# A change to a kernel

A Trainium2 kernel in raw Bass. Each change is traced through the code before it is run; then its result is given, and at the end why.

## The inputs

From the reference program:

~~~python
kernel_name = 'mk_gnn_ffn_d1_gnn_r8_b538a9'
_drawn_inputs = setup_inputs
def setup_inputs(seed: int=0):
    np.random.seed(seed)
    _w = jnp.asarray
    def _rec_inputs():
        import jax
        import jax.numpy as jnp
        _gk = jax.random.key(seed)
        x = -6.415e-05 + 1 * jax.random.normal(jax.random.fold_in(_gk, 1), (2500, 512), jnp.float32)
        src = jax.random.randint(jax.random.fold_in(_gk, 2), (80000,), 0, 2500, jnp.int32)
        dst = jax.random.randint(jax.random.fold_in(_gk, 3), (80000,), 0, 2500, jnp.int32)
        _o = jnp.argsort(dst, stable=True)
        src = src[_o]
        dst = dst[_o]
        return (x, src, dst)
    x, src, dst = _rec_inputs()
    def _L0_gnn_setup():
        import jax, jax.numpy as jnp
        import numpy as np
        N_NODES = 2500
        key = jax.random.key(seed)
        ks = jax.random.split(key, 6)
        d = 512
        E = 80000
        x = jax.random.normal(ks[0], (N_NODES, d), dtype=jnp.float32)
        edge_index = jax.random.randint(ks[1], (2, E), 0, N_NODES, dtype=jnp.int64)
        s = 1.0 / np.sqrt(d)
        W1 = jax.random.uniform(ks[2], (d, d), jnp.float32, -s, s)
        b1 = jax.random.uniform(ks[3], (d,), jnp.float32, -s, s)
        W2 = jax.random.uniform(ks[4], (d, d), jnp.float32, -s, s)
        b2 = jax.random.uniform(ks[5], (d,), jnp.float32, -s, s)
        return {'x': x, 'edge_index': edge_index, 'W1': W1, 'b1': b1, 'W2': W2, 'b2': b2}
    _L0_gnn_all = _L0_gnn_setup()
    _L0_gnn_in = {k: v for k, v in _L0_gnn_all.items() if k in ('W1', 'b1', 'W2', 'b2')}
    del _L0_gnn_all
    def _L0_ffn_setup():
        import jax, jax.numpy as jnp
        import numpy as np
        B, L, D, H, E, K = (8, 1024, 512, 256, 8, 2)
        SCALE = 0.02
        key = jax.random.key(seed)
        ks = jax.random.split(key, 6)
        return {'x': jax.random.normal(ks[0], (B, L, D), dtype=jnp.float32), 'Wg': jax.random.normal(ks[1], (D, E), dtype=jnp.float32) * SCALE, 'W1': jax.random.normal(ks[2], (E, D, H), dtype=jnp.float32) * SCALE, 'b1': jax.random.normal(ks[3], (E, H), dtype=jnp.float32) * SCALE, 'W2': jax.random.normal(ks[4], (E, H, D), dtype=jnp.float32) * SCALE, 'b2': jax.random.normal(ks[5], (E, D), dtype=jnp.float32) * SCALE}
    _L0_ffn_all = _L0_ffn_setup()
    _L0_ffn_in = {k: v for k, v in _L0_ffn_all.items() if k in ('Wg', 'W1', 'b1', 'W2', 'b2')}
    del _L0_ffn_all
    return {'x': x, 'src': src, 'dst': dst, 'L0_gnn_W1': _L0_gnn_in['W1'], 'L0_gnn_b1': _L0_gnn_in['b1'], 'L0_gnn_W2': _L0_gnn_in['W2'], 'L0_gnn_b2': _L0_gnn_in['b2'], 'L0_ffn_Wg': _L0_ffn_in['Wg'], 'L0_ffn_W1': _L0_ffn_in['W1'], 'L0_ffn_b1': _L0_ffn_in['b1'], 'L0_ffn_W2': _L0_ffn_in['W2'], 'L0_ffn_b2': _L0_ffn_in['b2']}
def setup_inputs(seed=0):
    import zlib
    import numpy as np
    out = dict(_drawn_inputs(seed))
    spreads = {}
    factors = {'L0_gnn_b1': 8.0, 'L0_gnn_b2': 3.601, 'L0_ffn_b1': 36.336, 'L0_ffn_b2': 6.562}
    for name, (base, spread) in spreads.items():
        noise = np.random.default_rng([zlib.crc32(name.encode()), seed]).standard_normal(out[name].shape)
        drawn = base * np.exp(spread * noise) if base else spread * noise
        out[name] = jnp.asarray(drawn.astype(out[name].dtype))
    for name, factor in factors.items():
        out[name] = (out[name] * factor).astype(out[name].dtype)
    return out
~~~

## The kernel

This version passes the check below. Parts that the changes do not touch are left out, as marked.

~~~python
from contextlib import ExitStack
import concourse.bass as bass
from concourse import mybir
F32 = mybir.dt.float32
F32R = mybir.dt.float32r
F16 = mybir.dt.float16
BF16 = mybir.dt.bfloat16
I32 = mybir.dt.int32
U32 = mybir.dt.uint32
ALU = mybir.AluOpType
ACT = mybir.ActivationFunctionType
AX = mybir.AxisListType
N, D, E = 2500, 512, 80000
P = 125
T = N // P
KC = D // 128
CH = 128
NCH = E // CH
CPP = NCH // P
W = 20
NW = N // W
MW = W * T
HW = W // 2
MH = MW // 2
KS = 4
SL = 2 * KS
FULL = 255
ROWS = 640
G = 5
GN = N // G
WG = NW // G
RING = 4
NE, H, HC = 8, 256, 2
B = 256
NB = (2 * N + NE * (B - 1)) // B
MOST = -(-N // B)
SPREAD = 8
NT = 2 * (NB + 1)
PAD = 512
SCALE = 32768.0
XB = 3
RAWS = 3
HALF = T // 4
BATCHES = ((0, 2), (2, 5), (5, 10), (10, 15), (15, 20))
ZF = 4
FLAWS_AT, ROWS_AT, FLAG_AT = 5, 7, 8
CUTS = (slice(0, 112), slice(112, P))
FAR = -1.0e4
EPS = 1e-5
ROUND = 12582912.0
EXPONENT = 255 << 23
LEAST, MOST_W = 2.0 ** -100, 2.0 ** 100
def gnn_moe(nc, x, src, dst, gW1, gb1, gW2, gb2, Wg, eW1, eb1, eW2, eb2, out):
    ctx = ExitStack()
    with ctx:
        def sem(name):
            return ctx.enter_context(nc.semaphore(name))
        def allocator(stack):
            return lambda name, shape, dt: stack.enter_context(nc.sbuf_tensor(name, shape, dt))
        edge_rows = nc.dram_tensor("edge_rows", [ROWS, 2 * CH], F32).ap()
        spans_d = nc.dram_tensor("spans_d", [2, NCH], F32).ap()
        xt_d = nc.dram_tensor("xt_d", [N, D], F32).ap()
        range_d = nc.dram_tensor("range_d", [1, 2 * NW + 1], I32).ap()
        counts_d = nc.dram_tensor("counts_d", [2, 128, T, N], BF16).ap()
# ... lines 65 to 77 left out
        sb = allocator(graph)
# ... lines 79 to 89 left out
        counts = sb("counts", [128, 2, T, GN], BF16)
        gather = ExitStack()
        slot_rows = allocator(gather)("slot_rows", [NW, SL, 2 * CH], F32)
        dst_next = allocator(gather)("dst_next", [P, 2, CPP * CH], I32)
        gather.close()
        closing = ExitStack()
        last_hi, last_lo = (allocator(closing)(n, [128, KC, GN], F32R) for n in ("last_hi", "last_lo"))
        closing.close()
        hot_key = sb("hot_key", [128, RING, SL, MH], F16)
        hot_lo = sb("hot_lo", [128, RING, SL, 128], F16)
        b1_col = sb("b1_col", [128, KC], F32)
        w1_scale = sb("w1_scale", [128, KC], F32)
        b2_row = sb("b2_row", [P, D], F32)
        key_w = sb("key_w", [128, NW, SL, 2], F16)
        lo_w = sb("lo_w", [128, NW, SL, 2], F16)
        iota_key = sb("iota_key", [128, MH], F16)
        iota_lo = sb("iota_lo", [128, 128], F16)
        win_base = sb("win_base", [128, 2, NW], F32)
        self_row = sb("self_row", [128, 255], F16)
        self_cols = sb("self_cols", [128, MW], F16)
        early = ExitStack()
        sb = allocator(early)
        x_in = sb("x_in", [P, 2 * HALF, D], F32)
        first_use = ExitStack()
        W1_size = allocator(first_use)("W1_size", [128, KC, D], F32)
        first_use.close()
        W2_raw = sb("W2_raw", [128, KC, D], F32)
        W1_sb = sb("W1_sb", [128, KC, D], F32)
        W1_most = sb("W1_most", [128, D], F32)
        w1_most = sb("w1_most", [128, KC], F32)
        w1_inverse = sb("w1_inverse", [128, KC], F32)
        xn = sb("xn", [P, 3, D], F32)
        xT = sb("xT", [128, 2, KC * P], F32)
        z = sb("z", [P, ZF, D], F32)
        stat1 = sb("stat1", [P, T, 6], F32)
        mv1 = sb("mv1", [P, T, 2], F32)
        std1 = sb("std1", [P, T], F32)
        rstd1 = sb("rstd1", [P, T], F32)
        shift1 = sb("shift1", [P, T], F32)
        dst_i = sb("dst_i", [P, CPP * CH], I32)
        src_i = sb("src_i", [P, CPP * CH], I32)
        edge_a = sb("edge_a", [P, CPP, CH], F32)
        edge_rows_sb = sb("edge_rows_sb", [P, CPP, 2, CH], F32)
        pad_rows = sb("pad_rows", [ROWS - NCH, 2 * CH], F32)
        spans = sb("spans", [P, 2, CPP], F32)
        spans_b = sb("spans_b", [NW, 2, NCH], F32)
        hit = sb("hit", [NW, 2, NCH], F32)
        chunk_up = sb("chunk_up", [NW, NCH], F32)
# ... lines 138 to 145 left out
        slot_i = sb("slot_i", [NW, 2, KS], I32)
        early.close()
        late = ExitStack()
        sb = allocator(late)
# ... lines 150 to 161 left out
        sb = allocator(ffn)
# ... lines 163 to 196 left out
        sb = allocator(route)
        before = sb("before", [P, P], F16)
# ... lines 199 to 218 left out
        ends_before = sb("ends_before", [1, NB, NE], F32)
        route.close()
        work = ExitStack()
        sb = allocator(work)
        xg = sb("xg", [128, XB, 2, D], F32)
        x_now = sb("x_now", [128, 2, D], F32)
        xT_hi, xT_lo = (sb(n, [128, KC, B], F32R) for n in ("xT_hi", "xT_lo"))
        b2_now = sb("b2_now", [128, 2, D], F32)
        parts = ExitStack()
        token_part = allocator(parts)("token_part", [P, 2 * T, 2, NT], F16)
        parts.close()
        he = sb("he", [128, HC, B], F32)
        he_hi, he_lo = (sb(n, [128, HC, B], F32R) for n in ("he_hi", "he_lo"))
        y = sb("y", [128, 2, 2, D], F32)
        work.close()
        ffn.close()
        psum = ctx.enter_context(nc.psum_tensor("psum", [128, 8, 512], F32))
        WIN, AGG, SM = 0, 2, 6
        TURNED = (WIN, WIN + 1, AGG + 2, AGG + 3)
        names = (
            "dst_in src_in next_blank next_in x_in_a x_in_b x_in_c x_in_d w1_in w2_in small_in tables spans_ready keys_ready "
            "spans_out spans_in rows_out idx_ready gathered rows_turned rows_used w1_size_ready w1_most_ready w1_turned w1_inverse_ready w1_spread w1_scaled "
            "stats_ready std_ready rstd_ready xn_ready xn_turned xn_T_ready z_done z_hi_ready z_ready z_lo_ready "
            "w2_hi_ready w_split flaws_ready flaws_done range_ready range_out range_in bounds_step bounds_ready bounds_out bounds_in "
            "gen_cleared gen_turned gen_taken gen_free gen_ready gen_win gen_half gen_split gen_stored gen_saved counts_in rest_in "
            "hot_ready win_done counts_ready counts_final agg_main agg_done relu_ready h1_hi_ready h1_split "
            "mlp2_done x2_ready std2_ready xt_ready res_in_a res_in_b res_in_c res_in_d res_sum x2_out_a x2_out_b x2_out_c x2_out_d xt_turned xt_T_ready gate_done "
            "gate_taken top_ready topi_ready dve_step act_step pool_step "
            "spare_out x2_landed route_tables chosen_ready ranked slots_known at_tile_ready parts_ready spread_ready spread_done tokens_ready "
            "shifted_ready exp_ready score_parts score_spread targets_ready "
            "ew_in_a ew_in_b ew_in_c w1_hi_ready w_hi_ready w_lo_ready eb_in b2_in_a b2_in_b xg_in_a xg_in_b xg_in_c x_now_ready turned xT_hi_ready xT_ready up_done "
            "gelu_ready he_ready down_done y0_taken y1_taken y_scaled waits_known rows_free y_out_a y_out_b").split()
        S = {n: sem(n) for n in names}
        block = ctx.enter_context(nc.Block())
        x_tiles = x.rearrange("(p t) d -> p t d", t=T)
        x_in_sems = [S["x_in_a"], S["x_in_b"], S["x_in_c"], S["x_in_d"]]
        res_in = [S["res_in_" + c] for c in "abcd"]
        x2_out = [S["x2_out_" + c] for c in "abcd"]
# ... lines 257 to 260 left out
        def stepper(eng, s):
            count = [0]
            def step(ins):
                ins.then_inc(s, 1)
                count[0] += 1
                eng.wait_ge(s, count[0])
            return step
        def counted(t):
            return WG * max(t - FLAG_AT, 0) // (T - 1 - FLAG_AT)
        def load_half(eng, n):
            for cut in CUTS:
                eng.dma_start(x_in[cut, HALF * (n % 2):HALF * (n % 2 + 1)], x_tiles[cut, HALF * n:HALF * (n + 1)]).then_inc(x_in_sems[n], 16)
        @block.sync
        def _(sp):
# ... lines 275 to 278 left out
            sp.wait_ge(S["spans_ready"], 1)
            sp.dma_start(spans_d.rearrange("a (p c) -> p a c", p=P), spans[:]).then_inc(S["spans_out"], 16)
            sp.wait_ge(S["tables"], 1)
            sp.dma_start(edge_rows[NCH:ROWS, :], pad_rows[:]).then_inc(S["rows_out"], 16)
            sp.wait_ge(S["keys_ready"], 1)
            for cut in CUTS:
                sp.dma_start(edge_rows[0:NCH, :].rearrange("(p c) e -> p (c e)", p=P)[cut],
                             edge_rows_sb[cut].rearrange("p c a e -> p (c a e)")).then_inc(S["rows_out"], 16)
            sp.wait_ge(S["spans_out"], 16)
            sp.dma_start(spans_b[:], spans_d.rearrange("(o a) c -> o a c", o=1).broadcast_to([NW, 2, NCH])).then_inc(S["spans_in"], 16)
            sp.wait_ge(S["next_blank"], 1)
            row = CPP * CH
            for n, ahead in enumerate((1, FULL)):
                sp.dma_start(dst_next[0:P - 1, n], dst[ahead:ahead + (P - 1) * row].rearrange("(p e) -> p e", e=row))\
                  .then_inc(S["next_in"], 16)
                sp.dma_start(dst_next[P - 1:P, n, 0:row - ahead], dst[ahead + (P - 1) * row:E].rearrange("(o e) -> o e", o=1))\
                  .then_inc(S["next_in"], 16)
            sp.wait_ge(S["xn_ready"], HALF)
            load_half(sp, 2)
            sp.wait_ge(S["range_ready"], 2)
# ... lines 299 to 316 left out
            def store(g, q):
                n = 4 * g + q
                rows = slice(n * P, (n + 1) * P)
                sp.wait_ge(S["xt_ready"], n + 1)
                for cut in CUTS:
                    sp.dma_start(out[rows, :][cut], x2[cut, q]).then_inc(x2_out[q], 16)
                    sp.dma_start(xt_d[rows, :][cut], xt[cut, q]).then_inc(x2_out[q], 16)
            def load_residual(g, q):
                for cut in CUTS:
                    sp.dma_start(x_res[cut, q], x[(4 * g + q) * P:(4 * g + q + 1) * P, :][cut]).then_inc(res_in[q], 16)
            def group_counts(n, g):
                return counts[:, g % 2], counts_d[n, :, :, g * GN:(g + 1) * GN]
            def load_expert(e):
                if e >= RAWS:
                    sp.wait_ge(S["w_hi_ready"], e - RAWS + 1)
                    sp.wait_ge(S["w_lo_ready"], e - RAWS + 1)
                sp.dma_start(w_raw[:, e % RAWS, 0].rearrange("p (k h) -> p k h", k=KC),
                             eW1[e].rearrange("(k p) h -> p k h", p=128)).then_inc(ew_in[e % RAWS], 16)
                sp.dma_start(w_raw[:, e % RAWS, 1].rearrange("p (k h) -> p k h", k=HC),
                             eW2[e].rearrange("(k p) h -> p k h", p=128)).then_inc(ew_in[e % RAWS], 16)
            sp.wait_ge(S["xn_ready"], 2 * HALF)
            load_half(sp, 3)
            sp.dma_start(out[N:N + PAD, :], x[0:PAD, :]).then_inc(S["spare_out"], 16)
            for it in range(G + 1):
# ... lines 341 to 353 left out
                if it < G:
                    sp.wait_ge(S["counts_ready"], WG * (it + 1))
                    with sp.If(flag > 0):
                        sp.dma_start(*group_counts(0, it)).then_inc(S["counts_in"], 16)
# ... lines 358 to 374 left out
            def load_bias(k):
                expert = sp.value_load(expert_i[0:1, k:k + 1], min_val=0, max_val=NE - 1)
                if k >= 2:
                    sp.wait_ge(S["y0_taken"], k)
                    sp.wait_ge(S["y1_taken"], k)
                sp.dma_start(b2_now[:, k % 2], eb2[bass.ds(expert, 1), :].broadcast_to([128, D])).then_inc(b2_in[k % 2], 16)
            def let_add(k):
                if k == 3:
                    sp.wait_ge(S["waits_known"], 1)
                if k >= 2:
                    sp.wait_ge(y_out[k % 2], 32 * (k // 2))
                if k in (1, 2):
                    sp.wait_ge(y_out[(k - 1) % 2], 32)
                elif k >= 3:
                    landed = sp.value_load(landed_i[0:1, k:k + 1], min_val=32, max_val=32 * NB)
                    sp.wait_ge(y_out[(k - 1) % 2], landed)
                sp.sem_inc(S["rows_free"], 1)
# ... lines 392 to 404 left out
        def _(pool):
# ... lines 406 to 434 left out
            def low_parts(a, b):
                for t in range(a, b):
                    pool.wait_ge(S["z_ready"], t + 1)
                    pool.wait_ge(S["z_hi_ready"], t + 1)
                    pool.tensor_tensor(z_lo[:, t], z[:, t % ZF], z_hi[:, t], ALU.subtract).then_inc(S["z_lo_ready"], 1)
            low_parts(0, 3)
            pool.wait_ge(S["idx_ready"], 1)
            pool.wait_ge(S["rows_out"], 48)
            for k in range(SL):
                pool.indirect_dma_start(out=slot_rows[:, k], out_offset=None, in_=edge_rows[:, :],
                                        in_offset=bass.IndirectOffsetOnAxis(ap=slot_i[:, k // KS, k % KS:k % KS + 1], axis=0),
                                        bounds_check=ROWS - 1).then_inc(S["gathered"], 16)
            low_parts(3, T)
            for k in range(KC):
# ... lines 449 to 451 left out
            def split_low(e):
                pool.wait_ge(S["w_hi_ready"], e + 1)
                pool.tensor_tensor(w1_lo[e][:], w_raw[:, e % RAWS, 0].rearrange("p (k h) -> p k h", k=KC), w1_hi[e][:].bitcast(F32), ALU.subtract)
                pool.tensor_tensor(w2_lo[e][:], w_raw[:, e % RAWS, 1].rearrange("p (k h) -> p k h", k=HC), w2_hi[e][:].bitcast(F32), ALU.subtract)\
                    .then_inc(S["w_lo_ready"], 1)
            pool.wait_ge(S["small_in"], 48)
            for g in range(G):
                for m in range(KC if g < G - 1 else 0):
                    pool.wait_ge(S["h1_hi_ready"], 4 * g + m + 1)
                    pool.tensor_tensor(h1_lo[:, m], h1[:, m], h1_hi[:, m].bitcast(F32), ALU.subtract).then_inc(S["h1_split"], 1)
                for q in range(4):
                    pool.wait_ge(res_in[q], 32 * (g + 1))
# ... lines 464 to 481 left out
            def gather(k):
                if k >= XB:
                    pool.wait_ge(S["x_now_ready"], k - XB + 1)
                for i in range(2):
                    pool.indirect_dma_start(out=xg[:, k % XB, i], out_offset=None, in_=xt_d[:, :],
                                            in_offset=bass.IndirectOffsetOnAxis(ap=token_i[:, 2 * k + i:2 * k + i + 1], axis=0)).then_inc(xg_in[k % XB], 16)
            def add_rows(k):
                pool.wait_ge(S["rows_free"], k + 1)
                for i in range(2):
                    pool.wait_ge(S["y_scaled"], 2 * k + i + 1)
                    pool.indirect_dma_start(out=out[:, :], in_=y[:, k % 2, i], in_offset=None,
                                            out_offset=bass.IndirectOffsetOnAxis(ap=target_i[:, 2 * k + i:2 * k + i + 1], axis=0),
                                            compute_op=ALU.add).then_inc(y_out[k % 2], 16)
# ... lines 495 to 505 left out
        def _(act):
            step = stepper(act, S["act_step"])
            act.dma_start(W1_sb[:], gW1.rearrange("(k p) n -> p k n", p=128)).then_inc(S["w1_in"], 16)
            for n in range(2):
                load_half(act, n)
# ... lines 511 to 513 left out
            act.wait_ge(S["w1_in"], 16)
            act.activation(W1_size[:], W1_sb[:], ACT.Abs).then_inc(S["w1_size_ready"], 1)
            act.wait_ge(S["tables"], 2)
            def roots(b):
                a, end = BATCHES[b]
                act.wait_ge(S["stats_ready"], b + 1)
                act.activation(std1[:, a:end], mv1[:, a:end, 1], ACT.Sqrt, bias=eps_t[0:P, 0:1]).then_inc(S["std_ready"], 1)
            def normal_rows(t):
                act.wait_ge(S["rstd_ready"], [t < end for _, end in BATCHES].index(True) + 1)
                if t >= 3:
                    act.wait_ge(S["xn_turned"], t - 2)
                act.activation(xn[:, t % 3], x_in[:, t % (2 * HALF)], ACT.Identity, scale=rstd1[:, t:t + 1], bias=shift1[:, t:t + 1])\
                   .then_inc(S["xn_ready"], 1)
            def normal_columns(t):
                act.wait_ge(S["xn_turned"], t + 1)
                if t >= 2:
                    act.wait_ge(S["z_done"], t - 1)
                act.activation(xT[:, t % 2], psum[:, SM + t % 2, 0:KC * P], ACT.Copy).then_inc(S["xn_T_ready"], 1)
            def split_z(t):
                act.wait_ge(S["z_done"], t + 1)
                act.activation(z_hi[:, t], psum[0:P, AGG + t % 2], ACT.Copy).then_inc(S["z_hi_ready"], 1)
                if t >= ZF:
                    act.wait_ge(S["z_lo_ready"], t - ZF + 1)
                act.activation(z[:, t % ZF], psum[0:P, AGG + t % 2], ACT.Copy).then_inc(S["z_ready"], 1)
            def take_counts(w):
                act.wait_ge(S["win_done"], w + 1)
                it, place = w // WG, W * (w % WG)
                if w % WG == 0 and it >= 2:
                    act.wait_ge(S["agg_done"], it - 1)
                act.activation(counts[:, it % 2, :, place:place + W], psum[:, WIN + w % 2, 0:MW].rearrange("p (w h) -> p h w", w=W),
                               ACT.Copy).then_inc(S["counts_ready"], 1)
            def std2(g, q):
                act.wait_ge(S["x2_ready"], 4 * g + q + 1)
                act.activation(ln2[:, q % 2, 8:9], ln2[:, q % 2, 7:8], ACT.Sqrt, bias=eps_t[0:P, 0:1]).then_inc(S["std2_ready"], 1)
            def gate_rows(g, q):
                n = 4 * g + q
                bank = WIN + q % 2 if g == G - 1 else SM if q == 2 else SM + 1
                act.wait_ge(S["xt_turned"], n + 1)
                if g >= 1:
                    act.wait_ge(S["gate_done"], n - 3)
                act.activation(gate_x[:, q], psum[:, bank, 0:KC * P], ACT.Copy).then_inc(S["xt_T_ready"], 1)
            def relu(g, m):
                if m == 0:
                    act.wait_ge(S["agg_done"], g + 1)
                    if g == 0:
                        act.wait_ge(S["w_split"], 1)
                    if g >= 1:
                        act.wait_ge(S["h1_split"], 4 * g)
                act.activation(h1[:, m], psum[:, AGG + m, 0:GN], ACT.Relu, bias=b1_col[:, m:m + 1], scale=w1_scale[:, m:m + 1])\
                   .then_inc(S["relu_ready"], 1)
            def relu_high(g, m):
                if g < G - 1 and g >= 1:
                    act.wait_ge(S["mlp2_done"], 4 * g)
                act.wait_ge(S["relu_ready"], 4 * g + m + 1)
                act.activation((last_hi if g == G - 1 else h1_hi)[:, m], h1[:, m], ACT.Copy).then_inc(S["h1_hi_ready"], 1)
            def split_high_up(e):
                act.wait_ge(ew_in[e % RAWS], 32 * (e // RAWS + 1))
                act.activation(w1_hi[e][:], w_raw[:, e % RAWS, 0].rearrange("p (k h) -> p k h", k=KC), ACT.Copy).then_inc(S["w1_hi_ready"], 1)
            def split_high_down(e):
                act.activation(w2_hi[e][:], w_raw[:, e % RAWS, 1].rearrange("p (k h) -> p k h", k=HC), ACT.Copy).then_inc(S["w_hi_ready"], 1)
            def split_high(e):
                split_high_up(e)
                split_high_down(e)
            roots(0)
            normal_rows(0)
            normal_rows(1)
            roots(1)
            normal_columns(0)
            for t in range(T):
                for b in (2, 3, 4):
                    if t + 4 == BATCHES[b][0]:
                        roots(b)
                if t + 2 < T:
                    normal_rows(t + 2)
                if t + 1 < T:
                    normal_columns(t + 1)
                split_z(t)
                for w in range(counted(t - 1), counted(t)):
                    take_counts(w)
            act.dma_start(W2_raw[:], gW2.rearrange("(k p) n -> p k n", p=128)).then_inc(S["w2_in"], 16)
            act.wait_ge(S["small_in"], 48)
            for it in range(1, G + 1):
                g = it - 2
                if 0 <= g:
                    for m in range(KC):
                        relu(g, m)
                    for m in range(KC):
                        relu_high(g, m)
                for j in range(WG):
                    if it < G:
                        take_counts(WG * it + j)
                    if it == 1 and 8 <= j < 8 + KC:
                        if j == 8:
                            act.wait_ge(S["w2_in"], 16)
                        act.activation(W2_hi[:, j - 8], W2_raw[:, j - 8], ACT.Copy).then_inc(S["w2_hi_ready"], 1)
                    for at, back, q in ((2, 1, 3), (6, 0, 0), (12, 0, 1), (17, 0, 2)):
                        if j == at and 0 <= g - back:
# ... lines 611 to 639 left out
            act.wait_ge(S["at_tile_ready"], 1)
            act.activation(token_part[:, :, 0], at_tile[:], ACT.Copy, scale=iota_p[:]).then_inc(S["parts_ready"], 1)
            def turned_high(k):
                for i in range(2):
                    act.wait_ge(S["turned"], 2 * k + i + 1)
                    act.activation(xT_hi[:, :, i * 128:(i + 1) * 128], psum[:, i].rearrange("p (c n) -> p c n", c=KC), ACT.Copy)\
                       .then_inc(S["xT_hi_ready"], 1)
            def take_block(k):
                act.wait_ge(xg_in[k % XB], 32 * (k // XB + 1))
                if k >= 1:
                    act.wait_ge(S["turned"], 2 * k)
                act.activation(x_now[:], xg[:, k % XB], ACT.Copy).then_inc(S["x_now_ready"], 1)
            take_block(0)
            turned_high(0)
# ... lines 654 to 678 left out
        def _(dve):
# ... lines 680 to 685 left out
            dve.tensor_reduce(spans[:, 1], dst_v, AX.X, ALU.max).then_inc(S["spans_ready"], 1)
            dve.wait_ge(S["w1_size_ready"], 1)
            step(dve.tensor_tensor(W1_most[:], W1_size[:, 0], W1_size[:, 1], ALU.max))
            step(dve.tensor_tensor(W1_most[:], W1_most[:], W1_size[:, 2], ALU.max))
            dve.tensor_tensor(W1_most[:], W1_most[:], W1_size[:, 3], ALU.max).then_inc(S["w1_most_ready"], 1)
            dve.wait_ge(S["src_in"], 32)
            step(dve.tensor_scalar(lo_part, src_v, 1.0 / T, 0.5 / T - 0.5, ALU.mult, ALU.add))
            step(dve.tensor_scalar(lo_part, lo_part, ROUND, ROUND, ALU.add, ALU.subtract))
            step(dve.scalar_tensor_tensor(edge_a[:], lo_part, -float(T), src_v, ALU.mult, ALU.add))
            dve.scalar_tensor_tensor(key_part, dst_v, float(T), edge_a[:], ALU.mult, ALU.add).then_inc(S["keys_ready"], 1)
            def statistics(b):
                a, end = BATCHES[b]
                for t in range(a, end):
                    dve.wait_ge(x_in_sems[t // HALF], 32)
                    ins = dve.bn_stats(stat1[:, t], x_in[:, t % (2 * HALF)])
                step(ins)
                for t in range(a, end):
                    ins = dve.bn_aggr(mv1[:, t], stat1[:, t])
                ins.then_inc(S["stats_ready"], 1)
            def scales(b):
                a, end = BATCHES[b]
                dve.wait_ge(S["std_ready"], b + 1)
                step(dve.reciprocal(rstd1[:, a:end], std1[:, a:end]))
                dve.scalar_tensor_tensor(shift1[:, a:end], mv1[:, a:end, 0], -1.0, rstd1[:, a:end], ALU.mult, ALU.mult)\
                   .then_inc(S["rstd_ready"], 1)
            def weight_scale():
                dve.wait_ge(S["w1_turned"], 1)
                step(dve.tensor_reduce(w1_most[:], psum[:, WIN].rearrange("p (m k) -> p m k", m=KC), AX.X, ALU.max))
                step(dve.tensor_scalar(w1_most[:], w1_most[:], LEAST, MOST_W, ALU.max, ALU.min))
                step(dve.tensor_scalar(w1_scale[:].bitcast(I32), w1_most[:].bitcast(I32), EXPONENT, None, ALU.bitwise_and))
                dve.tensor_scalar(w1_inverse[:].bitcast(I32), w1_scale[:].bitcast(I32), -1, 254 << 23, ALU.mult, ALU.add)\
                   .then_inc(S["w1_inverse_ready"], 1)
            def scale_weights():
                dve.wait_ge(S["w1_spread"], 1)
                for k in range(KC):
                    ins = dve.tensor_tensor(W1_sb[:, k], W1_sb[:, k], psum[:, WIN + 1], ALU.mult)
                ins.then_inc(S["w1_scaled"], 1)
            def find_windows():
                dve.wait_ge(S["tables"], 1)
                dve.wait_ge(S["spans_in"], 16)
                for a in range(2):
                    step(dve.tensor_scalar(hit[:, a], spans_b[:, 1], win_lo[:, a:a + 1], None, ALU.is_lt, ALU.add,
                                           accum_out=first[:, a:a + 1]))
                for a in range(2):
                    ins = dve.tensor_scalar(slot_i[:, a], slot_iota[:], first[:, a:a + 1], None, ALU.add)
                ins.then_inc(S["idx_ready"], 1)
                for a in range(2):
                    step(dve.tensor_scalar(hit[:, a], spans_b[:, 0], win_hi[:, a:a + 1], None, ALU.is_le, ALU.add,
                                           accum_out=last[:, a:a + 1]))
                step(dve.scalar_tensor_tensor(flaw[:, 0:2], first[:], float(KS), last[:], ALU.add, ALU.is_lt))
                dve.wait_ge(S["next_in"], 64)
                for n, op in enumerate((ALU.is_gt, ALU.is_equal)):
                    step(dve.tensor_tensor(edge_a[:].rearrange("p c e -> p (c e)"), dst_i[:], dst_next[:, n], op))
                    step(dve.tensor_reduce(flaw[:, n + 2:n + 3], edge_a[:], AX.XY, ALU.max))
                step(dve.tensor_reduce(flaw[:, 4:5], flaw[:, 0:4], AX.X, ALU.add))
                dve.tensor_copy(flaw[:, 0:1], flaw[:, 4:5]).then_inc(S["flaws_ready"], 1)
            def take_rows(k):
                at = 256 * (k % 2)
                keys = psum[:, TURNED[k // 2], at:at + NW].rearrange("p (w o) -> p w o", o=1)
                lows = psum[:, TURNED[k // 2], at + 128:at + 128 + NW].rearrange("p (w o) -> p w o", o=1)
                base = win_base[:, k // KS].rearrange("p (w o) -> p w o", o=1)
                dve.tensor_tensor(key_w[:, :, k], keys.broadcast_to([128, NW, 2]), base.broadcast_to([128, NW, 2]), ALU.subtract)
                dve.tensor_copy(lo_w[:, :, k], lows.broadcast_to([128, NW, 2])).then_inc(S["rows_used"], 1)
            statistics(0)
            weight_scale()
            scales(0)
            scale_weights()
            statistics(1)
            scales(1)
            statistics(2)
            scales(2)
            find_windows()
            statistics(3)
            dve.wait_ge(S["flaws_done"], 1)
            dve.tensor_scalar(flag_i[:], psum[0:1, WIN, 510:511], 1.0, None, ALU.min).then_inc(S["range_ready"], 2)
            scales(3)
            dve.wait_ge(S["tables"], 2)
            dve.wait_ge(S["rows_turned"], SL)
            for k in range(SL):
                take_rows(k)
            dve.wait_ge(S["rows_used"], SL)
            dve.wait_ge(S["range_in"], 16)
            flag = dve.value_load(range_row[0:1, 2 * NW:], min_val=0, max_val=1)
            with dve.If(flag > 0):
                bounds = stepper(dve, S["bounds_step"])
                bounds(dve.tensor_scalar(hit[:, 0], spans_b[:, 0], win_hi[:, 1:2], None, ALU.is_le))
                bounds(dve.scalar_tensor_tensor(hit[:, 0], spans_b[:, 1], win_lo[:, 0:1], hit[:, 0], ALU.is_ge, ALU.mult))
                for n, places in enumerate((chunk_down, chunk_up)):
                    bounds(dve.tensor_tensor(hit[:, 1], hit[:, 0], places[:], ALU.mult))
                    bounds(dve.tensor_reduce(whole[:, n:n + 1], hit[:, 1], AX.X, ALU.max))
                bounds(dve.tensor_scalar(whole[:, 0:1], whole[:, 0:1], -1.0, float(NCH), ALU.mult, ALU.add))
                bounds(dve.tensor_copy(span_i[:, 0:1], whole[:, 0:1]))
                dve.scalar_tensor_tensor(span_i[:, 1:2], whole[:, 0:1], 1.0, whole[:, 1:2], ALU.add, ALU.max)\
# ... lines 779 to 783 left out
                dve.wait_ge(S["gen_turned"], 1)
                for n, (table, j) in enumerate((table, j) for table in (key_all, lo_all) for j in range(CPP)):
                    place = table[:, 0:NCH].rearrange("p (c j) -> p j c", j=CPP)[:, j]
                    dve.tensor_copy(place, psum[:, TURNED[1 + n // 4], 128 * (n % 4):128 * (n % 4) + P]).then_inc(S["gen_taken"], 1)
# ... lines 788 to 790 left out
                with dve.Fori(0, NW) as w:
# ... lines 792 to 805 left out
                    dve.wait_ge(S["gen_half"], w + 1)
                    dve.tensor_tensor(gen_counts[:, 1], window_sum, gen_counts[:, 0], ALU.subtract).then_inc(S["gen_split"], 1)
                dve.wait_ge(S["gen_stored"], NW + 1)
            def one_hots(w):
                if w >= RING:
                    dve.wait_ge(S["win_done"], w - RING + 1)
                for hot, iota, value, width in ((hot_key, iota_key, key_w, MH), (hot_lo, iota_lo, lo_w, 128)):
                    shape = [128, SL, width // 2, 2]
                    ins = dve.tensor_tensor(hot[:, w % RING].rearrange("p s (n two) -> p s n two", two=2),
                                            iota[:].rearrange("p (o n two) -> p o n two", o=1, two=2).broadcast_to(shape),
                                            value[:, w].rearrange("p s (o two) -> p s o two", o=1).broadcast_to(shape),
                                            ALU.is_equal)
                ins.then_inc(S["hot_ready"], 1)
            def residual(g, q):
                n = 4 * g + q
                bank = AGG + q if g == G - 1 else SM + q % 2
                dve.wait_ge(S["mlp2_done"], n + 1)
                dve.wait_ge(S["res_sum"], n + 1)
                if g >= 1:
                    dve.wait_ge(x2_out[q], 64 * g)
                step(dve.tensor_tensor(x2[:, q], psum[0:P, bank, :], x_res[:, q], ALU.add))
                step(dve.bn_stats(ln2[:, q % 2, 0:6], x2[:, q]))
                dve.bn_aggr(ln2[:, q % 2, 6:8], ln2[:, q % 2, 0:6]).then_inc(S["x2_ready"], 1)
            def residual_end(g, q):
                n = 4 * g + q
                dve.wait_ge(S["std2_ready"], n + 1)
                if g >= 1:
                    dve.wait_ge(S["xt_turned"], n - 3)
                step(dve.reciprocal(ln2[:, q % 2, 9:10], ln2[:, q % 2, 8:9]))
                dve.tensor_scalar(xt[:, q], x2[:, q], ln2[:, q % 2, 6:7], ln2[:, q % 2, 9:10],
                                  ALU.subtract, ALU.mult).then_inc(S["xt_ready"], 1)
            def gate_take(g, q):
                n = 4 * g + q
                bank = WIN + q % 2 if g == G - 1 else SM if q == 2 else SM + 1
                dve.wait_ge(S["gate_done"], n + 1)
                dve.tensor_copy(logits[:, n], psum[0:P, bank, 0:NE]).then_inc(S["gate_taken"], 1)
                dve.wait_ge(S["gate_taken"], n + 1)
                dve.max(top[:, n], logits[:, n]).then_inc(S["top_ready"], 1)
                dve.wait_ge(S["top_ready"], n + 1)
                dve.max_index(topi[:, n], top[:, n], logits[:, n]).then_inc(S["topi_ready"], 1)
            for w in range(WG):
                one_hots(w)
                if w == 5:
                    statistics(4)
                    scales(4)
            for it in range(1, G + 1):
                g = it - 2
                for j in range(WG):
                    if it < G:
                        one_hots(WG * it + j)
                    for at, back, q in ((1, 1, 1), (3, 1, 2), (10, 1, 3), (22, 0, 0)):
                        if j == at and 0 <= g - back:
                            gate_take(g - back, q)
                    for at, back, q in ((4, 1, 3), (8, 0, 0), (14, 0, 1), (19, 0, 2)):
                        if j == at and 0 <= g - back:
                            residual(g - back, q)
                        if j == at + 1 and 0 <= g - back:
                            residual_end(g - back, q)
            gate_take(G - 2, 1)
            gate_take(G - 2, 2)
            for m in range(KC):
                dve.wait_ge(S["h1_hi_ready"], 4 * (G - 1) + m + 1)
                dve.tensor_tensor(last_lo[:, m], h1[:, m], last_hi[:, m].bitcast(F32), ALU.subtract).then_inc(S["h1_split"], 1)
            residual(G - 2, 3)
            residual_end(G - 2, 3)
# ... lines 871 to 878 left out
            def split_low_up(e):
                dve.wait_ge(S["w1_hi_ready"], e + 1)
                dve.tensor_tensor(w1_lo[e][:], w_raw[:, e % RAWS, 0].rearrange("p (k h) -> p k h", k=KC), w1_hi[e][:].bitcast(F32), ALU.subtract)
            def split_low_down(e):
                dve.wait_ge(S["w_hi_ready"], e + 1)
                if e == RAWS:
                    dve.wait_ge(S["w_lo_ready"], RAWS)
                dve.tensor_tensor(w2_lo[e][:], w_raw[:, e % RAWS, 1].rearrange("p (k h) -> p k h", k=HC), w2_hi[e][:].bitcast(F32), ALU.subtract)\
                   .then_inc(S["w_lo_ready"], 1)
# ... lines 888 to 919 left out
            def twice(ap):
                return ap.rearrange("p (n o) -> p n o", o=1).broadcast_to([P, 2 * T, 2])
            def pairs(ap):
                return ap.rearrange("p n (s two) -> p n s two", two=2)
            def row_pairs(ap, rows):
                return ap.rearrange("p (o s two) -> p o s two", o=1, two=2).broadcast_to([P, rows, ap.shape[-1] // 2, 2])
            def pair_over(ap, rows, width):
                return ap.rearrange("p n (o two) -> p n o two", o=1).broadcast_to([P, rows, width // 2, 2])
# ... lines 928 to 948 left out
            step(dve.scalar_tensor_tensor(token_f[:], psum[:, 2, NT:2 * NT], float(P), token_low[:], ALU.mult, ALU.add))
            dve.tensor_scalar(token_i[:], token_f[:], 1.0, 0.0, ALU.subtract, ALU.max).then_inc(S["tokens_ready"], 1)
            dve.wait_ge(S["exp_ready"], 1)
            step(dve.tensor_reduce(total[:], shifted[:], AX.X, ALU.add))
# ... lines 953 to 970 left out
            def turned_low(k):
                for i in range(2):
                    dve.wait_ge(S["xT_hi_ready"], 2 * k + i + 1)
                    part = slice(i * 128, (i + 1) * 128)
                    dve.tensor_tensor(xT_lo[:, :, part], psum[:, i].rearrange("p (c n) -> p c n", c=KC),
                                      xT_hi[:, :, part].bitcast(F32), ALU.subtract).then_inc(S["xT_ready"], 1)
            split_low_down(3)
            split_low_up(4)
# ... lines 979 to 986 left out
            for k in range(NB):
                for m in range(HC):
                    dve.wait_ge(S["gelu_ready"], HC * k + m + 1)
                    if k >= 1:
                        dve.wait_ge(S["down_done"], 2 * k)
                    dve.tensor_tensor(he_lo[:, m], he[:, m], he_hi[:, m].bitcast(F32), ALU.subtract).then_inc(S["he_ready"], 1)
                turned_low(k + 1)
                if 1 <= k < 7:
                    (split_low_down, split_low_up)[k % 2](5 + (k - 1) // 2)
                dve.wait_ge(b2_in[k % 2], 16 * (k // 2 + 1))
                if k >= 2:
                    dve.wait_ge(y_out[k % 2], 32 * (k // 2))
                for i, taken in enumerate((S["y0_taken"], S["y1_taken"])):
                    dve.wait_ge(S["down_done"], 2 * k + i + 1)
                    dve.tensor_tensor(y[:, k % 2, i], psum[:, 4 + i], b2_now[:, k % 2], ALU.add).then_inc(taken, 1)
        @block.tensor
        def _(pe):
            mm = pe.matmul
            pe.wait_ge(S["tables"], 2)
            pe.wait_ge(S["w1_most_ready"], 1)
            for m in range(KC):
                ins = pe.transpose(psum[:, WIN, m * 128:(m + 1) * 128], W1_most[:, m * 128:(m + 1) * 128], ident[:])
            ins.then_inc(S["w1_turned"], 1)
            pe.wait_ge(S["w1_inverse_ready"], 1)
            for m in range(KC):
                ins = pe.transpose(psum[:, WIN + 1, m * 128:(m + 1) * 128], w1_inverse[:, m:m + 1].broadcast_to([128, 128]), ident[:])
            ins.then_inc(S["w1_spread"], 1)
            def turn_normal(t):
                pe.wait_ge(S["xn_ready"], t + 1)
                if t >= 2:
                    pe.wait_ge(S["xn_T_ready"], t - 1)
                for c in range(KC):
                    ins = pe.transpose(psum[:, SM + t % 2, c * P:(c + 1) * P], xn[:, t % 3, c * 128:(c + 1) * 128], ident[0:P, 0:P])
                ins.then_inc(S["xn_turned"], 1)
            def first_layer(t):
                pe.wait_ge(S["xn_T_ready"], t + 1)
                if t == 0:
                    pe.wait_ge(S["w1_scaled"], 1)
                if t >= 2:
                    pe.wait_ge(S["z_ready"], t - 1)
                for k in range(KC):
                    ins = mm(psum[0:P, AGG + t % 2], xT[:, t % 2, k * P:(k + 1) * P], W1_sb[:, k], start=(k == 0), stop=(k == KC - 1))
                ins.then_inc(S["z_done"], 1)
            def flaw_sum():
                pe.wait_ge(S["flaws_ready"], 1)
                mm(psum[0:1, WIN, 510:511], flaw[:, 0:1], ones[:], start=True, stop=True).then_inc(S["flaws_done"], 1)
            def turn_rows():
                pe.wait_ge(S["gathered"], 16 * SL)
                pe.wait_ge(S["range_ready"], 1)
                for k in range(SL):
                    at = 256 * (k % 2)
                    pe.transpose(psum[:, TURNED[k // 2], at:at + NW], slot_rows[:, k, 0:CH], ident[0:NW, 0:NW])
                    pe.transpose(psum[:, TURNED[k // 2], at + 128:at + 128 + NW], slot_rows[:, k, CH:2 * CH], ident[0:NW, 0:NW])\
                      .then_inc(S["rows_turned"], 1)
            turn_normal(0)
            for t in range(FLAG_AT + 1):
                turn_normal(t + 1)
                first_layer(t)
# ... lines 1045 to 1050 left out
            with pe.If(flag > 0):
                pe.wait_ge(S["rows_used"], SL)
                for n, (v, j) in enumerate((v, j) for v in range(2) for j in range(CPP)):
                    ins = pe.transpose(psum[:, TURNED[1 + n // 4], 128 * (n % 4):128 * (n % 4) + P], edge_rows_sb[:, j, v], ident[0:P, 0:P])
# ... lines 1055 to 1060 left out
                with pe.Fori(0, NW) as w:
# ... lines 1062 to 1065 left out
                    with pe.Fori(start, end) as c:
                        n = pe.snap(visit, min_val=0, max_val=NW * NCH)
                        pe.wait_ge(S["gen_ready"], n + 1)
                        mm(bank, gen_lo[:], gen_key[:], start=False, stop=False).then_inc(S["gen_free"], 1)
                        pe.reg_add(visit, visit, 1)
                    mm(psum[0:127, WIN, 0:MW], self_row[:, 128:255], self_cols[:], start=False, stop=True)\
                      .then_inc(S["gen_win"], 1)
            def window(w):
                if w >= 2:
                    pe.wait_ge(S["counts_ready"], w - 1)
                pe.wait_ge(S["hot_ready"], w + 1)
                for k in range(SL):
                    a = k // KS
                    mm(psum[:, WIN + w % 2, a * MH:(a + 1) * MH], hot_lo[:, w % RING, k], hot_key[:, w % RING, k],
                       start=(k == 0), stop=False)
                mm(psum[:, WIN + w % 2, 0:MW:T + 1], self_row[:, 127 - w:255 - w], self_cols[:, 0:MW:T + 1],
                   start=False, stop=True).then_inc(S["win_done"], 1)
            def sums_tile(g, t):
                if t == 0:
                    pe.wait_ge(S["counts_final"], g + 1)
                    if g == 0:
                        pe.wait_ge(S["z_ready"], T)
                        pe.wait_ge(S["rows_used"], SL)
                if g == 0:
                    pe.wait_ge(S["z_lo_ready"], t + 1)
                for n, half in enumerate((z_hi, z_lo)):
                    for c in range(KC):
# ... lines 1093 to 1131 left out
            def gate_bank(g, q):
                return WIN + q % 2 if g == G - 1 else SM if q == 2 else SM + 1
# ... lines 1134 to 1146 left out
            def gate(g, q):
                n = 4 * g + q
                pe.wait_ge(S["xt_T_ready"], n + 1)
                for c in range(KC):
                    ins = mm(psum[0:P, gate_bank(g, q), 0:NE], gate_x[:, q, c * P:(c + 1) * P], Wg_sb[:, c],
                             start=(c == 0), stop=(c == KC - 1))
                ins.then_inc(S["gate_done"], 1)
# ... lines 1154 to 1192 left out
            mm(psum[0:P, 0, 0:T * NE], before[:], choices, start=True, stop=True)
            mm(psum[0:P, 1, 0:T * NE], ones16[:], choices, start=True, stop=True).then_inc(S["ranked"], 1)
            pe.wait_ge(S["parts_ready"], 2)
            for n in range(2 * T):
# ... lines 1197 to 1201 left out
            def turn(k):
                pe.wait_ge(S["x_now_ready"], k + 1)
                for i in range(2):
                    for c in range(KC):
                        ins = pe.transpose(psum[:, i, c * 128:(c + 1) * 128], x_now[:, i, c * 128:(c + 1) * 128], ident[:])
                    ins.then_inc(S["turned"], 1)
# ... lines 1208 to 1252 left out
_INS = ["x", "src", "dst", "L0_gnn_W1", "L0_gnn_b1", "L0_gnn_W2", "L0_gnn_b2",
        "L0_ffn_Wg", "L0_ffn_W1", "L0_ffn_b1", "L0_ffn_W2", "L0_ffn_b2"]
def kernel(**inputs):
# ... lines 1256 to 1260 left out
    for name in _INS:
        a = _np.ascontiguousarray(inputs[name])
        arrays[f"in_{name}"] = a
        args.append(nc.dram_tensor(f"in_{name}", a.shape, mybir.dt.from_np(a.dtype), kind="ExternalInput").ap())
    args.append(nc.dram_tensor("out_x", (N + PAD, D), F32, kind="ExternalOutput").ap())
# ... lines 1266 to 1269 left out
~~~

## The check

Each version is built for the chip and then run in the instruction-level simulator with its race detector on. The run must end, and the outputs must be finite and agree with the reference within bounds. A version can fail by a data race, a semaphore race, a deadlock, NaN or inf, wrong values, a read of memory that it has not written, or a refusal by the build. The simulator fills memory that was never written with NaN and refuses most reads of bytes that still belong to an earlier tile.

## Change 1, to the kernel above

~~~diff
--- before.py
+++ after.py
@@ -113,13 +113,19 @@
         first_use = ExitStack()
         W1_size = allocator(first_use)("W1_size", [128, KC, D], F32)
         first_use.close()
-        W2_raw = sb("W2_raw", [128, KC, D], F32)
-        W1_sb = sb("W1_sb", [128, KC, D], F32)
+        second_use = ExitStack()
+        W2_raw = allocator(second_use)("W2_raw", [128, KC, D], F32)
+        second_use.close()
+        W1_hi = sb("W1_hi", [128, KC, D], F32R)
+        in_place = ExitStack()
+        W1_sb = allocator(in_place)("W1_sb", [128, KC, D], F32)
+        in_place.close()
+        W1_lo = sb("W1_lo", [128, KC, D], F32R)
         W1_most = sb("W1_most", [128, D], F32)
         w1_most = sb("w1_most", [128, KC], F32)
         w1_inverse = sb("w1_inverse", [128, KC], F32)
         xn = sb("xn", [P, 3, D], F32)
-        xT = sb("xT", [128, 2, KC * P], F32)
+        xn_T_hi, xn_T_lo = (sb(n, [128, 2, KC * P], F32R) for n in ("xn_T_hi", "xn_T_lo"))
         z = sb("z", [P, ZF, D], F32)
         stat1 = sb("stat1", [P, T, 6], F32)
         mv1 = sb("mv1", [P, T, 2], F32)
@@ -237,8 +243,8 @@
         TURNED = (WIN, WIN + 1, AGG + 2, AGG + 3)
         names = (
             "dst_in src_in next_blank next_in x_in_a x_in_b x_in_c x_in_d w1_in w2_in small_in tables spans_ready keys_ready "
-            "spans_out spans_in rows_out idx_ready gathered rows_turned rows_used w1_size_ready w1_most_ready w1_turned w1_inverse_ready w1_spread w1_scaled "
-            "stats_ready std_ready rstd_ready xn_ready xn_turned xn_T_ready z_done z_hi_ready z_ready z_lo_ready "
+            "spans_out spans_in rows_out idx_ready gathered rows_turned rows_used w1_size_ready w1_most_ready w1_turned w1_inverse_ready w1_spread w1_scaled w1_split "
+            "stats_ready std_ready rstd_ready xn_ready xn_turned xn_T_hi_ready xn_T_ready W1_hi_ready z_done z_hi_ready z_ready z_lo_ready "
             "w2_hi_ready w_split flaws_ready flaws_done range_ready range_out range_in bounds_step bounds_ready bounds_out bounds_in "
             "gen_cleared gen_turned gen_taken gen_free gen_ready gen_win gen_half gen_split gen_stored gen_saved counts_in rest_in "
             "hot_ready win_done counts_ready counts_final agg_main agg_done relu_ready h1_hi_ready h1_split "
@@ -528,7 +534,7 @@
                 act.wait_ge(S["xn_turned"], t + 1)
                 if t >= 2:
                     act.wait_ge(S["z_done"], t - 1)
-                act.activation(xT[:, t % 2], psum[:, SM + t % 2, 0:KC * P], ACT.Copy).then_inc(S["xn_T_ready"], 1)
+                act.activation(xn_T_hi[:, t % 2], psum[:, SM + t % 2, 0:KC * P], ACT.Copy).then_inc(S["xn_T_hi_ready"], 1)
             def split_z(t):
                 act.wait_ge(S["z_done"], t + 1)
                 act.activation(z_hi[:, t], psum[0:P, AGG + t % 2], ACT.Copy).then_inc(S["z_hi_ready"], 1)
@@ -577,8 +583,11 @@
             roots(0)
             normal_rows(0)
             normal_rows(1)
+            normal_columns(0)
+            for k in range(KC):
+                act.wait_ge(S["w1_scaled"], k + 1)
+                act.activation(W1_hi[:, k], W1_sb[:, k], ACT.Copy).then_inc(S["W1_hi_ready"], 1)
             roots(1)
-            normal_columns(0)
             for t in range(T):
                 for b in (2, 3, 4):
                     if t + 4 == BATCHES[b][0]:
@@ -718,8 +727,17 @@
             def scale_weights():
                 dve.wait_ge(S["w1_spread"], 1)
                 for k in range(KC):
-                    ins = dve.tensor_tensor(W1_sb[:, k], W1_sb[:, k], psum[:, WIN + 1], ALU.mult)
-                ins.then_inc(S["w1_scaled"], 1)
+                    dve.tensor_tensor(W1_sb[:, k], W1_sb[:, k], psum[:, WIN + 1], ALU.mult).then_inc(S["w1_scaled"], 1)
+                for k in range(KC):
+                    dve.wait_ge(S["W1_hi_ready"], k + 1)
+                    ins = dve.tensor_tensor(W1_lo[:, k], W1_sb[:, k], W1_hi[:, k].bitcast(F32), ALU.subtract)
+                ins.then_inc(S["w1_split"], 1)
+            def columns_low(t):
+                dve.wait_ge(S["xn_T_hi_ready"], t + 1)
+                if t >= 2:
+                    dve.wait_ge(S["z_done"], t - 1)
+                dve.tensor_tensor(xn_T_lo[:, t % 2], psum[:, SM + t % 2, 0:KC * P], xn_T_hi[:, t % 2].bitcast(F32), ALU.subtract)\
+                   .then_inc(S["xn_T_ready"], 1)
             def find_windows():
                 dve.wait_ge(S["tables"], 1)
                 dve.wait_ge(S["spans_in"], 16)
@@ -752,13 +770,21 @@
             scale_weights()
             statistics(1)
             scales(1)
+            columns_low(0)
+            columns_low(1)
             statistics(2)
             scales(2)
+            columns_low(2)
             find_windows()
+            for t in range(3, 6):
+                columns_low(t)
             statistics(3)
             dve.wait_ge(S["flaws_done"], 1)
             dve.tensor_scalar(flag_i[:], psum[0:1, WIN, 510:511], 1.0, None, ALU.min).then_inc(S["range_ready"], 2)
+            columns_low(6)
             scales(3)
+            for t in range(7, FLAG_AT + 1):
+                columns_low(t)
             dve.wait_ge(S["tables"], 2)
             dve.wait_ge(S["rows_turned"], SL)
             for k in range(SL):
@@ -843,11 +869,15 @@
                 dve.max(top[:, n], logits[:, n]).then_inc(S["top_ready"], 1)
                 dve.wait_ge(S["top_ready"], n + 1)
                 dve.max_index(topi[:, n], top[:, n], logits[:, n]).then_inc(S["topi_ready"], 1)
-            for w in range(WG):
-                one_hots(w)
-                if w == 5:
-                    statistics(4)
-                    scales(4)
+            one_hots(0)
+            one_hots(1)
+            for t in range(FLAG_AT + 1, T):
+                columns_low(t)
+                for w in range(2 + counted(t - 1), min(2 + counted(t), WG)):
+                    one_hots(w)
+                    if w == 5:
+                        statistics(4)
+                        scales(4)
             for it in range(1, G + 1):
                 g = it - 2
                 for j in range(WG):
@@ -1021,11 +1051,14 @@
             def first_layer(t):
                 pe.wait_ge(S["xn_T_ready"], t + 1)
                 if t == 0:
-                    pe.wait_ge(S["w1_scaled"], 1)
+                    pe.wait_ge(S["w1_split"], 1)
                 if t >= 2:
                     pe.wait_ge(S["z_ready"], t - 1)
+                trio = [(xn_T_hi, W1_hi[:]), (xn_T_hi, W1_lo[:]), (xn_T_lo, W1_hi[:])]
                 for k in range(KC):
-                    ins = mm(psum[0:P, AGG + t % 2], xT[:, t % 2, k * P:(k + 1) * P], W1_sb[:, k], start=(k == 0), stop=(k == KC - 1))
+                    for n, (x_, w_) in enumerate(trio):
+                        ins = mm(psum[0:P, AGG + t % 2], x_[:, t % 2, k * P:(k + 1) * P], w_[:, k], start=(k == 0 and n == 0),
+                                 stop=(k == KC - 1 and n == 2))
                 ins.then_inc(S["z_done"], 1)
             def flaw_sum():
                 pe.wait_ge(S["flaws_ready"], 1)
~~~

### Trace

1. Hunks in order.
 - Buffers: `W2_raw` moves to a closed stack, so `W1_size`, `W2_raw` and `W1_hi` (F32R, 8192 B per partition) share one place. `W1_sb` and `W1_lo` share the next. `xT` (4000 B) becomes `xn_T_hi` and `xn_T_lo` (8000 B).
 - Names: semaphores `w1_split`, `xn_T_hi_ready`, `W1_hi_ready` are added.
 - ScalarE: `normal_columns` writes `xn_T_hi` from banks 6/7. `normal_columns(0)` moves before `roots(1)`, followed by four `W1_hi` copies.
 - VectorE `scale_weights`: one `w1_scaled` per k, then four in-place subtractions, then `w1_split`.
 - VectorE `columns_low`: new reader of banks 6/7, incrementing `xn_T_ready`.
 - VectorE order: calls for t=0..8 are threaded through the prologue, t=9..19 between the `one_hots`.
 - TensorE `first_layer`: waits for `w1_split`, 12 matmuls instead of 4.

2. Shared bytes, first place. Does `W1_hi` overwrite a live `W1_size`? `W1_size` is last read by the `W1_most` ops before `w1_most_ready`. `W1_hi[:, 0]` waits `w1_scaled` 1, which VectorE issues after `w1_spread`, and that descends from `w1_most_ready` through TensorE. Closed. Does the load of `W2_raw` overwrite a live `W1_hi`? `act.dma_start(W2_raw[:], ...)` follows `split_z(19)`, whose `act.wait_ge(S["z_done"], 20)` comes after the last matmul reading `W1_hi`; the Trainium skill's TensorE page says matmuls complete in program order. VectorE's reads of `W1_hi` precede `w1_split`, which `first_layer(0)` waited for. Closed by `z_done`.

3. Shared bytes, second place. `W1_lo[:, k]` is written over `W1_sb[:, k]`. Remaining readers of `W1_sb[:, k]`: the ScalarE copy, finished at `W1_hi_ready` k+1, which VectorE waits for; the in-place multiply, before `w1_scaled` k+1, for which that copy waited; the `W1_size` activation, long before; and the subtraction itself, same address and element order, one element per position. VectorE also reads what its own multiply wrote. Is that read-after-write covered? The multiply increments `w1_scaled`, ScalarE waits k+1, and VectorE waits on ScalarE: a semaphore round trip. TensorE no longer reads `W1_sb` at all.

4. Operand legality. Copying to an F32R tensor and subtracting with `.bitcast(F32)` is the form of `xT_hi`/`xT_lo`. `columns_low` has one PSUM input and one SBUF input, within the limit of one PSUM tensor for VectorE. Matmul: stationary `x_[:, t % 2, k*125:(k+1)*125]`, F32R, moving `[128, 512]`, output 512 fp32 in one bank. Both operands are F32R in all three pairs. `start` holds only for k=0, n=0 and `stop` only for k=3, n=2: one group of 12 per bank 2+t%2. The omitted product is low times low, of second order.

5. Banks 6/7. Bank 6+t%2 is written by `turn_normal(t)`, read by ScalarE, then by VectorE after `xn_T_hi_ready` t+1, so those two never meet on it. `turn_normal(t+2)` waits `xn_T_ready` t+1, now the later of the two readers. `xn_T_hi[t%2]` is rewritten by `normal_columns(t+2)` after `z_done` t+1. Is VectorE's read of it covered? `first_layer(t)` waited `xn_T_ready` t+1, so `z_done` implies it. `xn_T_lo` has its own `z_done` wait.

6. Prologue deadlock, start. ScalarE: roots(0), rows 0 and 1, columns(0), four copies, roots(1). `columns(0)` needs `xn_turned` 1; TensorE reaches `turn_normal(0)` after `w1_inverse_ready`, which VectorE gives in `weight_scale`, before `scales(0)`. The copies need `w1_scaled`, needing only `w1_spread`. VectorE in `scale_weights` waits for the copies; ScalarE before them needs only `rstd_ready` 1, already given. No circle. Then `statistics(1)`, roots(1), `scales(1)`, `columns_low(0)`, `columns_low(1)`: the latter needs columns(1) at ScalarE t=0, after `normal_rows(2)` with `rstd_ready` 2, given.

7. Prologue, middle. `scales(2)` needs roots(2) at ScalarE t=1, after `split_z(0)`, `z_done` 1: `first_layer(0)` has `xn_T_ready` 1 and `w1_split`. `columns_low(2)` needs columns(2) at t=1: `turn_normal(2)` needs `xn_T_ready` 1. In `find_windows` nothing waits on a tile t beyond what is done. `columns_low(3..5)` need ScalarE t=2..4, with rows 4..6 on batches 1 and 2; `split_z(4)` needs `z_lo_ready` 1, from the Pool's `low_parts(0, 3)`. Then `flaws_done`: with `FLAWS_AT = 5` the sum would follow `first_layer(5)` (its call is in left-out lines), needing `xn_T_ready` 6, given. `columns_low(6)` needs columns(6) at t=5. `scales(3)` needs roots(3) at t=6, behind `split_z(5)`, `z_done` 6: reachable. `columns_low(7)` needs `turn_normal(7)` with `xn_T_ready` 6, and (8) needs `turn_normal(8)` with `xn_T_ready` 7. `turn_rows` then feeds `take_rows`; nothing before it awaits `rows_used`.

8. Steady part. counted: 8→0, 9→2, 10→4, 11→6, 12→9, 13→11, 14→13, 15→15, 16→18, 17→20, 18→22, 19→25. New VectorE windows: t=9: 2,3; t=10: 4,5; t=12: 8,9,10; t=18: 22,23; t=19: 24 only by `min`. With 0 and 1 first, all 25 appear once, ascending.
 The TensorE loop that issues these windows is left out; ScalarE's `take_counts` order at each t is printed and is taken as its pace. At t=10 `one_hots(5)` waits `win_done` 2, windows 0 and 1 of t=9, whose hots are ready. Then `scales(4)` waits for roots(4) at ScalarE t=11. Can ScalarE get there? It needs `z_done` 11 (`columns_low(10)` done) and `win_done` 4 (windows 2,3, hots given at t=9; `counts_ready` 1 and 2 given at t=9). Yes. At t=12 `one_hots(10)` waits `win_done` 7, window 6, behind `first_layer(12)`, and `columns_low(12)` was issued just before. At t=19 `one_hots(24)` needs `win_done` 21, window 20 of t=18. No circle.

9. Semaphores. Each new one has a single incrementing engine. `w1_scaled` now reaches 4; its printed waits are k+1 on ScalarE. `xn_T_ready` moves wholly to VectorE, 20 increments in tile order. `W1_hi_ready` and `w1_hi_ready` are distinct strings.

10. Placement. The early region grows by 4000 B, and `z` and all that follows it shift by as much; `W2_raw`, the longest-lived early buffer, keeps its offset. Does a late buffer now lie over an early one still in use? The late list is left out, so neither that overlap nor the SBUF total can be formed. The new buffers themselves are dead at `z_done` 20, as `xT` was.

11. Weighing. No printed line shows an unordered access, an illegal operand or a wait circle. The riskiest new access is `W1_lo` written over `W1_sb`, closed by `dve.wait_ge(S["W1_hi_ready"], k + 1)`; the riskiest wait is `scales(4)` inside the t loop, closed by step 8. The residue is the unseen placement and TensorE loop. A pass is forecast.

Verdict before the run: it passes the check (chance of passing: 79 in 100).

### Result

The version passed the check. It also gave the right result on a Trainium2 chip.

## Why change 1 passed

A near version deadlocked:

~~~text
DeadlockException: Deadlock detected!
simulate(): machine quiescent with 28 timeline(s) still parked — deadlock:
  core 0 I-1132: parked on SemWait { wait: SyncWait { sync_type: semaphore, id: 138, ant_name: Some("z_ready"), wait_mode: sem_ge_imm, wait_value: Some(1), wait_reg: None }, receive_overhead_ns: 8 }
  core 0 I-1779: parked on SemWait { wait: SyncWait { sync_type: semaphore, id: 128, ant_name: Some("stats_ready"), wait_mode: sem_ge_imm, wait_value: Some(2), wait_reg: None }, receive_overhead_ns: 8 }
[cut]
~~~

From that version to this one:

~~~diff
--- before.py
+++ after.py
@@ -584,9 +584,9 @@
             normal_rows(0)
             normal_rows(1)
-            roots(1)
             normal_columns(0)
             for k in range(KC):
                 act.wait_ge(S["w1_scaled"], k + 1)
                 act.activation(W1_hi[:, k], W1_sb[:, k], ACT.Copy).then_inc(S["W1_hi_ready"], 1)
+            roots(1)
             for t in range(T):
                 for b in (2, 3, 4):
~~~

The place most likely to break is the new circle of waits between ScalarE and VectorE. In this change VectorE's `scale_weights` no longer runs through alone: its subtractions wait on `dve.wait_ge(S["W1_hi_ready"], k + 1)`, so ScalarE must reach the `W1_hi` copies before VectorE can go on to `statistics(1)`.

The order `normal_columns(0)`, the four copies, then `roots(1)` keeps this open. Before the copies, from `roots(0)` on, ScalarE waits for `stats_ready` 1, `rstd_ready` 1 and `xn_turned` 1, all given without `statistics(1)`.

In the near version `roots(1)` stood before the copies. It waits `act.wait_ge(S["stats_ready"], b + 1)`, that is 2, which `statistics(1)` gives only after `scale_weights`. ScalarE waits for `stats_ready`, VectorE for `W1_hi_ready`. The message shows the first half, a wait on `stats_ready` for 2; the wait on `z_ready` for 1 fits the Pool's `low_parts(0, 3)`, likely a consequence, since no `z` tile is made. VectorE's own wait is not in the lines shown, so that half comes from the code.

The rule is from the code: each engine meets its waits in program order, so a wait may not stand before work that its own signaller needs before it gives that signal. The original kernel had `roots(1)` before `normal_columns(0)` safely, because `scale_weights` waited on nothing from ScalarE.

The trace in hindsight. The forecast was right. Step 6 decided it: "VectorE in `scale_weights` waits for the copies; ScalarE before them needs only `rstd_ready` 1, already given", which is the circle of the near version, closed. Step 11 ranks `scales(4)` as the riskiest wait; the near version shows that the nearer risk was the place of `roots(1)` before the copies, which step 6 had traced but step 11 did not name. The counted values in step 8 recompute as written. Steps 7, 8 and 10 rested partly on left-out lines (the `flaw_sum` call, the TensorE window loop, the late buffers); the pass settles these doubts for the simulator, and the right result on the chip for that run.

To carry over. When a change makes one engine wait in its prologue on a second engine's new work, check every wait that the second engine meets before that work: none may need a signal that the first engine gives only afterwards.
